# A change to a kernel

A Trainium2 kernel in raw Bass. Each change is traced through the code before it is run; then its result is given, and at the end why.

## The inputs

From the reference program:

~~~python
kernel_name = 'mk_adj_resnorm_d2_adj_r2_10c3be'
~~~

The reference program's inputs, by name, type and shape:

~~~text
x: float32 [128, 64, 384]
adj: float32 [128, 64, 64]
L0_gnn_Wq: float32 [384, 384]
L0_gnn_bq: float32 [384]
L0_gnn_Wk: float32 [384, 384]
L0_gnn_bk: float32 [384]
L0_gnn_Wv: float32 [384, 384]
L0_gnn_bv: float32 [384]
L0_gnn_beta: float32 []
L1_gnn_Wl: float32 [2, 384, 384]
L1_gnn_bl: float32 [2, 384]
L1_gnn_Ws: float32 [2, 384, 384]
L1_gnn_bs: float32 [2, 384]
L1_gnn_Wr: float32 [2, 384, 384]
L1_gnn_br: float32 [2, 384]
L1_gnn_ln_w: float32 [2, 384]
L1_gnn_ln_b: float32 [2, 384]
~~~

## The kernel

This version passes the check below. Parts that the changes do not touch are left out, as marked.

~~~python
from contextlib import ExitStack
import concourse.bass as bass
from concourse import mybir
F32 = mybir.dt.float32
F32R = mybir.dt.float32r
ALU = mybir.AluOpType
ACT = mybir.ActivationFunctionType
AX_X = mybir.AxisListType.X
B, N, D, H = 128, 64, 384, 12
HD = D // H
P = 128
KC = D // P
GRAPHS = P // N
T = 2
TOK = T * P
UNITS = B * N // TOK
ROWG = P // HD
HC = H // ROWG
PAIRS = H // 2
VW = HD + 1
NW = 9
BANK = 512
MW = D + 2
MPAD = 416
STAGES_BEFORE, STAGES_AFTER = 2, 1
PREWARM = 20
NEG = 9000000000000000.0
SCALE_ATT = float(HD) ** -0.5
SCALE_DI = float(D) ** -0.5
EPS_OUTER, EPS_INNER, EPS_SUM = 1e-5, 1e-12, 1e-10
EARLY, MID, LATE, FINAL = 2, 1, 0, -1
LEFT, RIGHT, SELF = 0, 1, 2
W_V, W_Q, W_K, W_LATE = 0, 1, 2, 3
class Step:
    def __init__(self, s):
        self.s = s
    def has(self, stage):
        return 0 <= self.s + stage < UNITS
    def unit(self, stage):
        return self.s + stage
    def slot(self, stage):
        return (self.s + stage) % 2
    def count(self, stage, per, k):
        value = (self.s + stage) * per + k
        return value if value > 0 else None
    def dma_count(self, stage):
        value = 16 * ((self.s + stage) // 2 + 1)
        return value if value > 0 else None
    def count_pair(self, stage):
        value = 32 * ((self.s + stage) // 2 + 1)
        return value if value > 0 else None
def turn(t, g):
    return g if t == 0 else 1 - g
def entries(l):
    return slice(0, T + l, 1 + l)
def need(eng, sem, value):
    if value is not None:
        eng.wait_ge(sem, value)
def steps(emit):
    for s in range(-STAGES_BEFORE, UNITS + STAGES_AFTER):
        emit(Step(s))
def resnorm_kernel(nc, x, xT, adj, adjT, w, cols, bv, vectors, out):
    ctx = ExitStack()
    with ctx:
        def sb(name, shape, dt=F32):
            return ctx.enter_context(nc.sbuf_tensor(name, shape, dt))
        def sem(name):
            return ctx.enter_context(nc.semaphore(name))
        w_hi = sb("w_hi", [P, NW, KC, D], F32R)
        w_lo = sb("w_lo", [P, NW, KC, D], F32R)
        kT = sb("kT", [P, KC, TOK])
        ident = sb("ident", [P, P])
        hlr = sb("hlr", [P, T, 2, MPAD])
        rows = sb("rows", [P, 9, D])
# ... lines 75 to 87 left out
        hT = sb("hT", [P, T, KC, P])
# ... lines 89 to 92 left out
        late = sb("late", [P, 9 * D])
        h_self = late[:, 0:2 * D].rearrange("p (t d) -> p t d", t=T)
        c0 = late[:, 2 * D:4 * D].rearrange("p (t d) -> p t d", t=T)
        c1 = late[:, 4 * D:6 * D].rearrange("p (t d) -> p t d", t=T)
        self_turned = late[:, 6 * D:7 * D]
        c = [c0, c1]
        x0_hi, x0_lo = (tile[:, :, :, :].rearrange("p t k i -> p (t k i)").rearrange("p (k n) -> p k n", k=KC)
                        for tile in (hT_hi, hT_lo))
        RAW = 3
        RAW_OF = {W_Q: 0, W_K: 1, W_V: 2}
        w_raw = [late[:, r * KC * D:(r + 1) * KC * D].rearrange("p (k d) -> p k d", k=KC)
                 for r in range(RAW)]
        columns = sb("columns", [P, 4 * KC + 1])
        bq_col, bk_col, g0_col, b0_col = (columns[:, i * KC:(i + 1) * KC] for i in range(4))
        beta_col = columns[:, 4 * KC:4 * KC + 1]
        diag_sel = sb("diag_sel", [P, N])
        minus_half = sb("minus_half", [P, T])
        bv_row = rows[:, 0, :]
        bias_row = [[rows[:, 1 + 3 * l + m, :] for m in range(3)] for l in range(2)]
# ... lines 112 to 121 left out
        def norm_tiles(name):
            return (sb(f"{name}_six", [P, T, 6]), sb(f"{name}_mv", [P, T, 2]), sb(f"{name}_var", [P, T]),
                    sb(f"{name}_rstd", [P, T]), sb(f"{name}_shift", [P, T]))
# ... lines 125 to 128 left out
        bank = [ctx.enter_context(nc.psum_tensor(f"bank{i}", [P, BANK], F32)) for i in range(8)]
        S_BANKS = bank[0:4]
        V_BANKS = [bank[3], bank[0]]
        QK_BANKS = [bank[1], bank[2], bank[2]]
        FIRST_V_BANKS = [[bank[4], bank[5]], [bank[6], bank[7]]]
        FIRST_QK_BANKS = [[bank[1], bank[2], bank[3]], [bank[1], bank[2], bank[5]]]
        FIRST_PT_BANKS = [bank[3], bank[0], bank[4]]
        PT_BANKS = [bank[3], bank[0], bank[1]]
        O_BANKS = [bank[3], bank[0]]
        H_BANKS = [bank[1], bank[2]]
        HT_BANKS = [bank[6], bank[7]]
        U_BANK = [bank[5], bank[6]]
        HLR_BANKS = [[bank[4], bank[6], bank[7], bank[5]], [bank[7], bank[4], bank[5], bank[6]]]
        AT_BANK = [bank[4], bank[7]]
        SELF_BANKS = [[bank[6], bank[7]], [bank[4], bank[5]]]
        CTX_BANKS = [[bank[5], bank[4]], [bank[6], bank[7]]]
        rows_in, bv_in, cols_in = sem("rows_in"), sem("bv_in"), sem("cols_in")
        wv_hi_set, wv_lo_set = sem("wv_hi_set"), sem("wv_lo_set")
        qk_raw_in = [sem(f"qk_raw_in{m}") for m in range(KC)]
        wqk_hi_set, wqk_lo_set = sem("wqk_hi_set"), sem("wqk_lo_set")
        raw_in = [sem(f"raw_in{r}") for r in range(RAW)]
        w_hi_set, w_lo_set = sem("w_hi_set"), sem("w_lo_set")
# ... lines 151 to 168 left out
        hT_psum = sem("hT_psum")
        hT_ready, hThi_ready, hTlo_ready = sem("hT_ready"), sem("hThi_ready"), sem("hTlo_ready")
# ... lines 171 to 182 left out
        z_ready = sem("z_ready")
        f_scaled, f_shifted, sum_ready = sem("f_scaled"), sem("f_shifted"), sem("sum_ready")
        ln2_stats, ln2_aggr, ln2_eps, ln2_rs, ln2_sh = (
            sem(n) for n in ("ln2_stats", "ln2_aggr", "ln2_eps", "ln2_rs", "ln2_sh"))
        y_ready, y_stored = sem("y_ready"), sem("y_stored")
        def v_banks(unit):
            return FIRST_V_BANKS[unit] if unit < 2 else V_BANKS
        def qk_bank(unit, m):
            return FIRST_QK_BANKS[unit][m] if unit < 2 else QK_BANKS[m]
        def pT_bank(unit, n):
            return FIRST_PT_BANKS[n] if unit == 0 else PT_BANKS[n]
        def raw_count(n):
            return 16 * (n // RAW + (1 if n % RAW == RAW_OF[W_V] else 0))
        block = ctx.enter_context(nc.Block())
        @block.sync
        def _(sp):
            def load_xT(st, ahead):
                need(sp, xlo_ready, st.count(ahead - 2, 1, 1))
                slot = st.slot(ahead)
                sp.dma_start(xT_in[:, slot], xT[st.unit(ahead)]).then_inc(xT_loaded[slot], 16)
            def load_x(st, ahead):
                slot = st.slot(ahead)
                need(sp, x_added, st.count(ahead - 2, 2, 2))
                sp.dma_start(x_in[:, slot], x[st.unit(ahead)]).then_inc(x_loaded[slot], 16)
                load_adj(st.unit(ahead))
            def load_adj(unit):
                slot = unit % 2
                sp.dma_start(adj_in[:, slot], adj[unit]).then_inc(adj_loaded[slot], 16)
                for g in range(GRAPHS):
                    half = slice(g * N, (g + 1) * N)
                    sp.dma_start(adjT_in[half, slot, :, half], adjT[unit, half]).then_inc(adjT_loaded[slot], 16)
            def raw_weight(n):
                if n in (3, 4):
                    sp.wait_ge(wqk_hi_set, 2 * KC)
                    sp.wait_ge(wqk_lo_set, 2 * KC)
                elif n == 5:
                    sp.wait_ge(wv_hi_set, KC)
                    sp.wait_ge(wv_lo_set, KC)
                else:
                    sp.wait_ge(w_hi_set, n - 5)
                    sp.wait_ge(w_lo_set, n - 5)
                sp.dma_start(w_raw[n % RAW], w[n]).then_inc(raw_in[n % RAW], 16)
            def move_v(st, stage):
                need(sp, v_staged, st.count(stage, 2, 2))
                need(sp, o_scaled, st.count(stage - 1, 2, 2))
                for g in range(GRAPHS):
                    for half in range(2):
                        src = v_stage[g * N:(g + 1) * N, :, half * PAIRS:(half + 1) * PAIRS, :]
                        dst = v_halves[half * N:(half + 1) * N, :, g, half * PAIRS * VW:(half + 1) * PAIRS * VW]
                        sp.dma_start(dst, src.rearrange("p t h d -> p t (h d)")).then_inc(v_moved, 16)
            sp.dma_start(xT_in[:, 0], xT[0]).then_inc(xT_loaded[0], 16)
            for m in range(KC):
                part = slice(m * P, (m + 1) * P)
                for n in (W_Q, W_K):
                    sp.dma_start(w_raw[RAW_OF[n]][:, :, part], w[n][:, :, part]).then_inc(qk_raw_in[m], 16)
                if m == 0:
                    sp.dma_start(columns[:, :], cols).then_inc(cols_in, 16)
            sp.dma_start(w_raw[RAW_OF[W_V]], w[W_V]).then_inc(raw_in[RAW_OF[W_V]], 16)
            sp.wait_ge(tiles_cleared, 4)
            def begin(st):
                load_adj(0)
                load_xT(st, EARLY + 1)
                sp.dma_start(bv_row, bv.partition_broadcast(P)).then_inc(bv_in, 16)
                raw_weight(3)
                raw_weight(4)
                sp.dma_start(x_in[:, 0], x[0]).then_inc(x_loaded[0], 16)
                raw_weight(5)
            def second(st):
                load_adj(1)
                sp.dma_start(x_in[:, 1], x[1]).then_inc(x_loaded[1], 16)
                move_v(st, MID)
                sp.dma_start(rows[:, 1:9, :].rearrange("p r d -> p (r d)"), vectors.partition_broadcast(P)
# ... lines 255 to 260 left out
            def step(st):
                if st.unit(EARLY) == 0:
                    begin(st)
                    return
                if st.unit(MID) == 0:
                    second(st)
                    return
                if st.has(EARLY + 1):
                    load_xT(st, EARLY + 1)
                if st.has(MID + 1):
                    load_x(st, MID + 1)
                if st.has(FINAL):
                    need(sp, y_ready, st.count(FINAL, 2, 2))
                    sp.dma_start(out[st.unit(FINAL)], c1).then_inc(y_stored, 16)
                if st.has(EARLY):
                    move_v(st, EARLY)
            steps(step)
            sp.wait_ge(y_stored, 16 * UNITS)
        @block.tensor
        def _(pe):
            def product(o, pairs, first=True, final=True):
                last = len(pairs) - 1
                for n, ((l_hi, l_lo), (r_hi, r_lo)) in enumerate(pairs):
                    nc.tensor.matmul(o, l_hi, r_hi, start=first and n == 0, stop=False)
                    nc.tensor.matmul(o, l_hi, r_lo, start=False, stop=False)
                    done = nc.tensor.matmul(o, l_lo, r_hi, start=False, stop=final and n == last)
                return done
            def weight(n, kc, lo=0, hi=D):
                return w_hi[:, n, kc, lo:hi], w_lo[:, n, kc, lo:hi]
            def x_tiles(unit):
                return (x0_hi, x0_lo) if unit == 0 else (xT_hi, xT_lo)
            def project_v(st, stage):
# ... lines 293 to 299 left out
                for t in range(T):
                    tok = slice(t * P, (t + 1) * P)
                    for kc in range(KC):
# ... lines 303 to 305 left out
                        done = product(v_banks(unit)[t][:, 0:D], [((hi[:, kc, tok], lo[:, kc, tok]), weight(W_V, kc))],
                                       first=kc == 0, final=kc == KC - 1)
                    done.then_inc(v_psum, 1)
            def project_qk(st, m):
                unit = st.unit(EARLY)
# ... lines 311 to 319 left out
                for n, wn in enumerate((W_Q, W_K)):
                    if unit == 0:
                        pe.wait_ge(wqk_hi_set, 2 * m + n + 1)
                        pe.wait_ge(wqk_lo_set, 2 * m + n + 1)
                    done = product(qk_bank(unit, m)[:, n * TOK:(n + 1) * TOK],
                                   [(weight(wn, kc, m * P, (m + 1) * P), (hi[:, kc, :], lo[:, kc, :]))
                                    for kc in range(KC)])
                done.then_inc(qk_psum, 1)
            def scores(st, stage):
                need(pe, qk_ready, st.count(stage, 6, 6))
                if st.unit(stage) >= 2:
                    need(pe, v_staged, st.count(stage, 2, 2))
                need(pe, hT_ready, st.count(stage - 1, 5, 2))
                need(pe, o_scaled, st.count(stage - 1, 2, 2))
                need(pe, pT_ready, st.count(stage - 1, 3, 3))
                for t in range(T):
                    for m in range(HC):
                        for g in range(GRAPHS):
                            tok = slice(t * P + g * N, t * P + (g + 1) * N)
                            for r in range(ROWG):
                                part = slice(r * HD, (r + 1) * HD)
                                col = (t * HC + m) * N
                                done = nc.tensor.matmul(S_BANKS[r][g * N:(g + 1) * N, col:col + N],
                                                        qT[part, m, tok], kT[part, m, tok], start=True, stop=True)
                done.then_inc(s_psum, 1)
            def transpose_probs(st):
                unit = st.unit(MID)
# ... lines 347 to 352 left out
                for t in range(T):
                    need(pe, p_ready, st.count(MID, 2, t + 1))
                    for j in range(PAIRS):
# ... lines 356 to 359 left out
                        if n % 4 == 3:
                            done.then_inc(pT_psum, 1)
            def attend(st):
                need(pe, v_moved, st.count(MID, 64, 64))
                for t in range(T):
                    need(pe, pT_ready, st.count(MID, 3, 2 + t))
                    o = O_BANKS[t][:, 0:H * VW].rearrange("p (h d) -> p h d", h=H)
                    for j in range(PAIRS):
                        h = ROWG * (j // 2) + j % 2
                        for g in range(GRAPHS):
                            v = v_halves[:, t, g, :].rearrange("p (s j d) -> p s j d", s=2, j=PAIRS)
                            done = nc.tensor.matmul(o[g * N:(g + 1) * N, h:h + 3:2, :],
                                                    pT[:, t * PAIRS + j, g * N:(g + 1) * N],
                                                    v[:, :, j, :], start=True, stop=True)
                    done.then_inc(o_psum, 1)
            def transpose_h(st):
                if st.has(EARLY):
                    need(pe, qk_ready, st.count(EARLY, 6, 6))
                need(pe, pT_ready, st.count(MID, 3, 3))
                for t in range(T):
                    need(pe, h0_ready, st.count(MID, 2, t + 1))
                    for kc in range(KC):
                        done = nc.tensor.transpose(H_BANKS[t][:, kc * P:(kc + 1) * P],
                                                   h0[:, st.slot(MID), t, kc * P:(kc + 1) * P], ident[:, :])
                    done.then_inc(hT_psum, 1)
            def transpose_z(st):
                need(pe, self_ready, st.count(LATE, 4, 2))
                need(pe, z_ready, st.count(LATE, 2, 2))
                for kc in range(KC):
                    for t in range(T):
                        at = (kc % 2) * TOK + t * P
                        done = nc.tensor.transpose(HT_BANKS[kc // 2][:, at:at + P],
                                                   c0[:, t, kc * P:(kc + 1) * P], ident[:, :])
                    if kc != 0:
                        done.then_inc(hT_psum, 1)
            def gram(st, l):
                if l == 0:
                    need(pe, self_ready, st.count(LATE, 4, 0))
                for t in range(T):
                    need(pe, hT_ready, st.count(LATE, 5, t + 1 if l == 0 else 5))
                    for kc in range(KC):
                        for g in range(GRAPHS):
                            a = hT[:, t, kc, g * N:(g + 1) * N]
                            done = nc.tensor.matmul(U_BANK[l][g * N:(g + 1) * N, t * N:(t + 1) * N], a, a,
                                                    start=kc == 0, stop=kc == KC - 1)
                done.then_inc(u_psum, 1)
            def project_h(st, l, t, m, dst):
                return product(dst[:, 0:D], [((hT_hi[:, t, kc, :], hT_lo[:, t, kc, :]), weight(W_LATE + 3 * l + m, kc))
                                             for kc in range(KC)])
# ... lines 409 to 423 left out
            def transpose_e(st, l):
                need(pe, hlr_ready, st.count(LATE, 8, 4 * l + 1))
                for t in range(T):
                    need(pe, e_ready, st.count(LATE, 4, 2 * l + t + 1))
                    done = nc.tensor.transpose(AT_BANK[l][:, t * P:(t + 1) * P],
                                               e_di[:, t].rearrange("p s k -> p (s k)"), ident[:, :])
                done.then_inc(eT_psum, 1)
            def project_self(st, l, t):
                if st.unit(LATE) == 0 and t == 0:
                    pe.wait_ge(w_hi_set, 3 + 3 * l)
                    pe.wait_ge(w_lo_set, 3 + 3 * l)
                need(pe, hlr_ready, st.count(LATE, 8, 4 * l + 2 + t))
                project_h(st, l, t, SELF, SELF_BANKS[l][t]).then_inc(self_psum, 1)
            def mix(st, l):
                need(pe, hlr_ready, st.count(LATE, 8, 4 * l + 4))
                need(pe, aT_ready, st.count(LATE, 2, l + 1))
                for m in (LEFT, RIGHT):
                    for t in range(T):
                        for g in range(GRAPHS):
                            rows_of, o = slice(g * N, (g + 1) * N), turn(t, g)
                            done = nc.tensor.matmul(CTX_BANKS[l][t][o * N:(o + 1) * N, 0:MW], aT[rows_of, t, m, rows_of],
                                                    hlr[rows_of, t, m, 0:MW], start=m == LEFT, stop=m == RIGHT)
                        if m == RIGHT:
                            done.then_inc(ctx_psum, 1)
            pe.wait_ge(mask_steps, 2)
            for n in range(PREWARM):
                nc.tensor.transpose(bank[7][:, 0:P], ident[:, :], ident[:, :])
            pe.wait_ge(consts_set, 1)
            def begin(st):
                for m in range(3):
                    project_qk(st, m)
            def second(st):
                scores(st, MID)
                project_v(st, MID)
                project_qk(st, 0)
                transpose_probs(st)
# ... lines 460 to 465 left out
            def step(st):
                late, mid, early = st.has(LATE), st.has(MID), st.has(EARLY)
                if st.unit(EARLY) == 0:
                    begin(st)
                    return
                if st.unit(MID) == 0:
                    second(st)
                    return
                if late:
                    gram(st, 0)
                    project_sides(st, 0)
                    transpose_e(st, 0)
                    project_self(st, 0, 0)
                    project_self(st, 0, 1)
                    mix(st, 0)
                if early:
                    project_v(st, EARLY)
                    project_qk(st, 0)
                    project_qk(st, 1)
                if late:
                    transpose_z(st)
                if mid:
                    transpose_probs(st)
                if early:
                    project_qk(st, 2)
                if mid:
                    attend(st)
                if late:
                    gram(st, 1)
                    project_sides(st, 1)
                    transpose_e(st, 1)
                    project_self(st, 1, 0)
                if mid:
                    transpose_h(st)
                if late:
                    project_self(st, 1, 1)
                if early:
                    scores(st, EARLY)
                if late:
                    mix(st, 1)
            steps(step)
        @block.scalar
        def _(act):
            def split_qk_weights():
                for m in range(KC):
                    part = slice(m * P, (m + 1) * P)
                    act.wait_ge(qk_raw_in[m], 32)
                    for n in (W_Q, W_K):
                        nc.scalar.activation(w_hi[:, n, :, part], w_raw[RAW_OF[n]][:, :, part], ACT.Copy
                                             ).then_inc(wqk_hi_set, 1)
            def split_v_weight():
                act.wait_ge(raw_in[RAW_OF[W_V]], 16)
                for kc in range(KC):
                    nc.scalar.activation(w_hi[:, W_V, kc], w_raw[RAW_OF[W_V]][:, kc], ACT.Copy).then_inc(wv_hi_set, 1)
            def scale_bq():
                act.wait_ge(cols_in, 16)
                nc.scalar.mul(bq_col, bq_col, SCALE_ATT).then_inc(bq_scaled, 1)
            def split_weight(n):
                act.wait_ge(raw_in[n % RAW], raw_count(n))
                nc.scalar.activation(w_hi[:, n], w_raw[n % RAW], ACT.Copy).then_inc(w_hi_set, 1)
            def split_x(st):
                slot = st.slot(EARLY)
# ... lines 528 to 532 left out
                hi = x0_hi if st.unit(EARLY) == 0 else xT_hi
                nc.scalar.activation(hi[:, :, :], xT_in[:, slot], ACT.Copy).then_inc(xhi_ready, 1)
            def take_qk(st, m):
                if st.unit(EARLY) == 0 and m == 0:
                    act.wait_ge(bq_scaled, 1)
                need(act, qk_psum, st.count(EARLY, 3, m + 1))
                need(act, s_psum, st.count(MID, 1, 1))
                held = qk_bank(st.unit(EARLY), m)
                nc.scalar.activation(qT[:, m, :], held[:, 0:TOK], ACT.Identity,
                                     bias=bq_col[:, m:m + 1], scale=SCALE_ATT).then_inc(qk_ready, 1)
                nc.scalar.activation(kT[:, m, :], held[:, TOK:2 * TOK], ACT.Identity,
                                     bias=bk_col[:, m:m + 1]).then_inc(qk_ready, 1)
            def exp_scores(st, t):
                need(act, s_shifted, st.count(MID, 2, t + 1))
                nc.scalar.activation(probs[:, t], probs[:, t], ACT.Exp).then_inc(p_ready, 1)
            def take_pT(st):
                need(act, o_psum, st.count(MID - 1, 2, 2))
                for n in range(3):
                    need(act, pT_psum, st.count(MID, 3, n + 1))
                    nc.scalar.activation(pT[:, 4 * n:4 * n + 4, :].rearrange("p j q -> p (j q)"),
                                         pT_bank(st.unit(MID), n)[:, :], ACT.Copy).then_inc(pT_ready, 1)
            def take_hT(st):
                need(act, u_psum, st.count(MID, 2, 0))
                need(act, hTlo_ready, st.count(MID, 4, 0))
                for t in range(T):
                    need(act, hT_psum, st.count(MID, 4, t + 1))
                    nc.scalar.activation(hT[:, t], H_BANKS[t][:, 0:D].rearrange("p (k i) -> p k i", k=KC), ACT.Copy
                                         ).then_inc(hT_ready, 1)
            def split_hT(st):
                need(act, hT_ready, st.count(MID, 5, 2))
                for t in range(T):
                    need(act, self_psum, st.count(MID, 4, t + 1 - 2))
                    nc.scalar.activation(hT_hi[:, t], hT[:, t], ACT.Copy).then_inc(hThi_ready, 1)
            def take_zT(st):
                need(act, u_psum, st.count(LATE, 2, 1))
                for kc in range(KC):
                    need(act, hT_psum, st.count(LATE, 4, 3 if kc < 2 else 4))
                    at = (kc % 2) * TOK
                    nc.scalar.activation(hT[:, :, kc, :],
                                         HT_BANKS[kc // 2][:, at:at + TOK].rearrange("p (t i) -> p t i", t=T),
                                         ACT.Relu, bias=b0_col[:, kc:kc + 1], scale=g0_col[:, kc:kc + 1]
                                         ).then_inc(hT_ready, 1)
            def split_zT(st):
                need(act, self_psum, st.count(LATE, 4, 2))
                need(act, hTlo_ready, st.count(LATE, 4, 2))
                need(act, hT_ready, st.count(LATE, 5, 5))
                for t in range(T):
                    nc.scalar.activation(hT_hi[:, t], hT[:, t], ACT.Copy).then_inc(hThi_ready, 1)
            def exp_gram(st, l):
                need(act, u_bias_ready, st.count(LATE, 2, l + 1))
                need(act, eT_psum, st.count(LATE, 2, l))
                need(act, dz_ready, st.count(LATE, 2, l))
                for t in range(T):
                    nc.scalar.activation(e_di[:, t], U_BANK[l][:, t * N:(t + 1) * N].unsqueeze(1).to_broadcast([P, 2, N]),
                                         ACT.Exp, bias=u_bias[:, t:t + 1], scale=SCALE_DI,
                                         accum_out=z_di[:, t:t + 1]).then_inc(e_ready, 1)
            def scale_self(st, l):
                need(act, diag_ready, st.count(LATE, 2, l + 1))
                need(act, self_ready, st.count(LATE, 4, 2 * l + 1))
                nc.scalar.activation(h_self[:, 0], h_self[:, 0], ACT.Copy, scale=diag[:, 0:1]).then_inc(self_scaled, 1)
            def scale_turned(st, l):
                need(act, ctx_ready[1 - l], st.count(LATE - 1 + l, 2, 2))
                need(act, self_ready, st.count(LATE, 4, 2 * l + 2))
                for g in range(GRAPHS):
                    rows_of, o = slice(g * N, (g + 1) * N), turn(1, g)
                    nc.scalar.activation(self_turned[o * N:(o + 1) * N], h_self[rows_of, 1], ACT.Copy,
                                         scale=diag[rows_of, 1:2]).then_inc(self_scaled, 1)
            def normalize(st, stage, tile, rstd, shift, s_shift, ready):
                need(act, s_shift, st.count(stage, 1, 1))
                for t in range(T):
                    nc.scalar.activation(tile(t), tile(t), ACT.Identity, bias=shift[:, t:t + 1],
                                         scale=rstd[:, t:t + 1]).then_inc(ready, 1)
            def normalize_inner(st):
                need(act, ln1_sh, st.count(LATE, 1, 1))
                for t in range(T):
                    nc.scalar.activation(c0[:, t], c0[:, t], ACT.Identity, bias=ln1_shift[:, t:t + 1],
                                         scale=ln1_rstd[:, t:t + 1]).then_inc(z_ready, 1)
            def normalize_h(st):
                slot = st.slot(MID)
                normalize(st, MID, lambda t: h0[:, slot, t], ln0_rstd, ln0_shift, ln0_sh, h0_ready)
            def begin(st):
                split_x(st)
                split_qk_weights()
                scale_bq()
                take_qk(st, 0)
                split_v_weight()
                take_qk(st, 1)
                take_qk(st, 2)
            def second(st):
                split_x(st)
                split_weight(3)
                split_weight(4)
                exp_scores(st, 0)
                exp_scores(st, 1)
                take_pT(st)
                take_qk(st, 0)
                split_weight(5)
                take_qk(st, 1)
                split_weight(6)
                take_qk(st, 2)
                normalize_h(st)
                take_hT(st)
                split_hT(st)
                split_weight(7)
                split_weight(8)
            def step(st):
                late, mid, early, final = st.has(LATE), st.has(MID), st.has(EARLY), st.has(FINAL)
                if st.unit(EARLY) == 0:
                    begin(st)
                    return
                if st.unit(MID) == 0:
                    second(st)
                    return
                if early:
                    split_x(st)
                if late:
                    exp_gram(st, 0)
                    scale_self(st, 0)
                    scale_turned(st, 0)
                if mid:
                    exp_scores(st, 0)
                if late:
                    normalize_inner(st)
                if mid:
                    exp_scores(st, 1)
                if early:
                    take_qk(st, 0)
                    take_qk(st, 1)
                if late:
                    take_zT(st)
                if mid:
                    take_pT(st)
                if late:
                    split_zT(st)
                if early:
                    take_qk(st, 2)
                if late:
                    exp_gram(st, 1)
                if final:
                    normalize(st, FINAL, lambda t: c1[:, t], ln2_rstd, ln2_shift, ln2_sh, y_ready)
                if mid:
                    normalize_h(st)
                    take_hT(st)
                if late:
                    scale_self(st, 1)
                if mid:
                    split_hT(st)
                if late:
                    scale_turned(st, 1)
            steps(step)
        @block.vector
        def _(dve):
            def split_x0():
                dve.wait_ge(xhi_ready, 1)
                dve.wait_ge(xT_loaded[0], 16)
                nc.vector.tensor_tensor(x0_lo, xT_in[:, 0], x0_hi.bitcast(F32), ALU.subtract).then_inc(xlo_ready, 1)
            def split_qk_weights():
                for m in range(KC):
                    part = slice(m * P, (m + 1) * P)
                    dve.wait_ge(qk_raw_in[m], 32)
                    for i, n in enumerate((W_Q, W_K)):
                        dve.wait_ge(wqk_hi_set, 2 * m + i + 1)
                        nc.vector.tensor_tensor(w_lo[:, n, :, part], w_raw[RAW_OF[n]][:, :, part],
                                                w_hi[:, n, :, part].bitcast(F32), ALU.subtract).then_inc(wqk_lo_set, 1)
            def split_v_weight():
                dve.wait_ge(raw_in[RAW_OF[W_V]], 16)
                for kc in range(KC):
                    dve.wait_ge(wv_hi_set, kc + 1)
                    nc.vector.tensor_tensor(w_lo[:, W_V, kc], w_raw[RAW_OF[W_V]][:, kc], w_hi[:, W_V, kc].bitcast(F32),
                                            ALU.subtract).then_inc(wv_lo_set, 1)
            def split_weight(n):
                dve.wait_ge(w_hi_set, n - 2)
                dve.wait_ge(raw_in[n % RAW], raw_count(n))
                nc.vector.tensor_tensor(w_lo[:, n], w_raw[n % RAW], w_hi[:, n].bitcast(F32),
                                        ALU.subtract).then_inc(w_lo_set, 1)
            def stats(st, stage, per, k, src, src_sem, six, mv, s_six, s_mv):
                for t in range(T):
                    need(dve, src_sem, st.count(stage, per, k + t + 1))
                    nc.vector.bn_stats(six[:, t], src(t)).then_inc(s_six, 1)
                for t in range(T):
                    need(dve, s_six, st.count(stage, per, k + t + 1))
                    nc.vector.bn_aggr(mv[:, t], six[:, t]).then_inc(s_mv, 1)
            def shift(st, stage, mv, rstd, out, s_rstd, s_out, per=1, k=1):
                need(dve, s_rstd, st.count(stage, per, k))
                nc.vector.scalar_tensor_tensor(out=out[:, :], in0=mv[:, :, 0], scalar=-1.0, in1=rstd[:, :],
                                               op0=ALU.mult, op1=ALU.mult).then_inc(s_out, 1)
            def stage_v(st, stage):
                if st.unit(stage) == 0:
                    dve.wait_ge(bv_in, 16)
                    dve.wait_ge(tiles_cleared, 4)
                need(dve, v_moved, st.count(stage - 1, 64, 64))
                for t in range(T):
                    need(dve, v_psum, st.count(stage, 2, t + 1))
                    nc.vector.tensor_tensor(v_stage[:, t, :, 0:HD],
                                            v_banks(st.unit(stage))[t][:, 0:D].rearrange("p (h d) -> p h d", h=H),
                                            bv_row.rearrange("p (h d) -> p h d", h=H), ALU.add
                                            ).then_inc(v_staged, 1)
            def make_add(st):
                slot = st.slot(EARLY)
                need(dve, adj_loaded[slot], st.dma_count(EARLY))
                if st.unit(EARLY) == 0:
                    dve.wait_ge(cols_in, 16)
                nc.vector.tensor_scalar(score_mask[:, :, :], adj_in[:, slot, 0:T], 0.0, -NEG, ALU.is_le, ALU.mult
                                        ).then_inc(mask_ready, 1)
                need(dve, mask_ready, st.count(EARLY, 1, 1))
                nc.vector.scalar_tensor_tensor(out=score_add[:, :, :], in0=adj_in[:, slot, 0:T], scalar=beta_col,
                                               in1=score_mask[:, :, :], op0=ALU.mult, op1=ALU.add
                                               ).then_inc(add_ready, 1)
            def mask_scores(st, lo, hi):
                need(dve, s_psum, st.count(MID, 1, 1))
                need(dve, add_ready, st.count(MID, 1, 1))
                need(dve, pT_psum, st.count(MID - 1, 3, 3))
                add = score_add[:, :, :].unsqueeze(2).to_broadcast([P, T, HC, N])
                for r in range(lo, hi):
                    nc.vector.tensor_tensor(probs[:, :, :, r % 2, r // 2, :],
                                            S_BANKS[r][:, 0:T * HC * N].rearrange("p (t m k) -> p t m k", t=T, m=HC),
                                            add, ALU.add).then_inc(s_masked, 1)
            def max_scores(st, t):
                need(dve, s_masked, st.count(MID, 4, 4))
                nc.vector.tensor_reduce(row_max[:, t * H:(t + 1) * H],
                                        probs[:, t].rearrange("p m r s k -> p (m r s) k"), AX_X, ALU.max
                                        ).then_inc(max_ready, 1)
            def heads_out(st):
                for t in range(T):
                    need(dve, o_psum, st.count(MID, 2, t + 1))
                    o = O_BANKS[t][:, 0:H * VW].rearrange("p (h d) -> p h d", h=H)
                    nc.vector.reciprocal(r_sum[:, t, :], o[:, :, HD]).then_inc(r_sum_ready, 1)
                    need(dve, r_sum_ready, st.count(MID, 2, t + 1))
                    nc.vector.tensor_tensor(h0[:, st.slot(MID), t, :].rearrange("p (h d) -> p h d", h=H),
                                            o[:, :, 0:HD], r_sum[:, t, :].unsqueeze(2).to_broadcast([P, H, HD]),
                                            ALU.mult).then_inc(o_scaled, 1)
            def stats_outer(st):
                slot = st.slot(MID)
                stats(st, MID, 2, 0, lambda t: h0[:, slot, t], x_added, ln0_six, ln0_mv, ln0_stats, ln0_aggr)
                need(dve, ln0_aggr, st.count(MID, 2, 2))
                nc.vector.tensor_scalar(ln0_var[:, :], ln0_mv[:, :, 1], EPS_OUTER, None, ALU.add
                                        ).then_inc(ln0_eps, 1)
            def hT_low(st):
                for t in range(T):
                    need(dve, hThi_ready, st.count(MID, 4, t + 1))
                    nc.vector.tensor_tensor(hT_lo[:, t], hT[:, t], hT_hi[:, t].bitcast(F32), ALU.subtract
                                            ).then_inc(hTlo_ready, 1)
            def zT_low(st):
                need(dve, hT_ready, st.count(LATE, 5, 5))
                for t in range(T):
                    need(dve, hThi_ready, st.count(LATE, 4, 2 + t + 1))
                    nc.vector.tensor_tensor(hT_lo[:, t], hT[:, t], hT_hi[:, t].bitcast(F32), ALU.subtract
                                            ).then_inc(hTlo_ready, 1)
            def max_gram(st, l):
                need(dve, u_psum, st.count(LATE, 2, l + 1))
                nc.vector.tensor_reduce(u_max[:, :], U_BANK[l][:, 0:T * N].rearrange("p (t k) -> p t k", t=T),
                                        AX_X, ALU.max).then_inc(u_max_ready, 1)
                need(dve, u_max_ready, st.count(LATE, 2, l + 1))
                nc.vector.tensor_scalar(u_bias[:, :], u_max[:, :], -SCALE_DI, None, ALU.mult
                                        ).then_inc(u_bias_ready, 1)
# ... lines 788 to 799 left out
            def sides_bias(st, l, t, m):
                need(dve, hlr_psum, st.count(LATE, 8, 4 * l + 2 * t + m + 1))
                need(dve, ctx_psum, st.count(LATE, 4, 2 * l))
                nc.vector.tensor_tensor(hlr[:, t, m, 0:D], HLR_BANKS[l][2 * t + m][:, 0:D], bias_row[l][m], ALU.add
                                        ).then_inc(hlr_ready, 1)
            def mask_aT(st, l):
                slot = st.slot(LATE)
                need(dve, ctx_psum, st.count(LATE, 4, 2 * l))
                need(dve, eT_psum, st.count(LATE, 2, l + 1))
                nc.vector.tensor_tensor(aT[:, :, :, :],
                                        AT_BANK[l][:, 0:T * P].rearrange("p (t i) -> p t i", t=T).unsqueeze(2)
                                        .to_broadcast([P, T, 2, P]),
                                        adj_side[:, slot, entries(l)], ALU.mult).then_inc(aT_ready, 1)
            def self_bias(st, l):
                for t in range(T):
                    need(dve, self_psum, st.count(LATE, 4, 2 * l + t + 1))
                    nc.vector.tensor_tensor(h_self[:, t], SELF_BANKS[l][t][:, 0:D], bias_row[l][SELF], ALU.add
                                            ).then_inc(self_ready, 1)
            def make_ctx(st, stage, l):
                need(dve, dz_ready, st.count(stage, 2, l + 1))
                if l == 1:
                    need(dve, y_stored, st.count(stage - 1, 16, 16))
                need(dve, ctx_psum, st.count(stage, 4, 2 * l + 1))
                nc.vector.tensor_tensor(den[:, l, 0:1], CTX_BANKS[l][0][:, D:D + 1], dz[:, 0:1], ALU.add
                                        ).then_inc(den_ready, 1)
                need(dve, self_scaled, st.count(stage, 6, 3 * l + 1))
                nc.vector.tensor_tensor(c[l][:, 0], CTX_BANKS[l][0][:, 0:D], h_self[:, 0], ALU.add
                                        ).then_inc(ctx_ready[l], 1)
                need(dve, ctx_psum, st.count(stage, 4, 2 * l + 2))
                for g in range(GRAPHS):
                    rows_of, o = slice(g * N, (g + 1) * N), turn(1, g)
                    turned = slice(o * N, (o + 1) * N)
                    nc.vector.tensor_tensor(den[turned, l, 1:2], CTX_BANKS[l][1][turned, D:D + 1], dz[rows_of, 1:2], ALU.add
                                            ).then_inc(den_ready, 1)
                need(dve, self_scaled, st.count(stage, 6, 3 * l + 3))
                nc.vector.tensor_tensor(c[l][:, 1], CTX_BANKS[l][1][:, 0:D], self_turned, ALU.add
                                        ).then_inc(ctx_ready[l], 1)
# ... lines 837 to 868 left out
            def begin(st):
                split_x0()
                split_qk_weights()
                split_v_weight()
                make_add(st)
            def second(st):
                mask_scores(st, 0, 4)
                max_scores(st, 0)
                max_scores(st, 1)
                stage_v(st, MID)
                split_weight(3)
                split_weight(4)
                make_add(st)
                heads_out(st)
                split_weight(5)
                stats_outer(st)
                shift(st, MID, ln0_mv, ln0_rstd, ln0_shift, ln0_rs, ln0_sh)
                stage_v(st, EARLY)
                hT_low(st)
                split_weight(6)
                split_weight(7)
            def step(st):
                late, mid, early, final = st.has(LATE), st.has(MID), st.has(EARLY), st.has(FINAL)
                if st.unit(EARLY) == 0:
                    begin(st)
                    return
                if st.unit(MID) == 0:
                    second(st)
                    return
                if final:
                    make_ctx(st, FINAL, 1)
                if late:
                    max_gram(st, 0)
                if mid:
                    mask_scores(st, 0, 4)
                if late:
                    sides_bias(st, 0, 0, LEFT)
                    take_diag(st, 0)
                    sides_bias(st, 0, 0, RIGHT)
                    sides_bias(st, 0, 1, LEFT)
                    sides_bias(st, 0, 1, RIGHT)
                    mask_aT(st, 0)
                    if st.unit(LATE) == 0:
                        split_weight(8)
                    self_bias(st, 0)
                if mid:
# ... lines 915 to 957 left out
            def then(ins):
                made[0] += 1
                ins.then_inc(mask_steps, 1)
                pool.wait_ge(mask_steps, made[0])
# ... lines 962 to 975 left out
            def split_x(st):
                need(pool, xhi_ready, st.count(EARLY, 1, 1))
                slot = st.slot(EARLY)
                need(pool, xT_loaded[slot], st.dma_count(EARLY))
                nc.gpsimd.tensor_tensor(xT_lo[:, :, :], xT_in[:, slot], xT_hi[:, :, :].bitcast(F32), ALU.subtract
                                        ).then_inc(xlo_ready, 1)
# ... lines 982 to 996 left out
            def shift_scores(st, t):
                need(pool, max_ready, st.count(MID, 2, t + 1))
                s = probs[:, t].rearrange("p m r s k -> p (m r s) k")
                nc.gpsimd.tensor_tensor(s, s, row_max[:, t * H:(t + 1) * H].unsqueeze(2).to_broadcast([P, H, N]),
                                        ALU.subtract).then_inc(s_shifted, 1)
            def add_x(st):
                slot = st.slot(MID)
                need(pool, x_loaded[slot], st.dma_count(MID))
                for t in range(T):
                    need(pool, o_scaled, st.count(MID, 2, t + 1))
                    nc.gpsimd.tensor_tensor(h0[:, slot, t], h0[:, slot, t], x_in[:, slot, t], ALU.add
                                            ).then_inc(x_added, 1)
            def inverse_root(st, stage, per, k, s_eps, var, rstd, s_rstd):
                need(pool, s_eps, st.count(stage, per, k))
                nc.gpsimd.tensor_tensor(rstd[:, :], var[:, :], minus_half[:, :], ALU.pow).then_inc(s_rstd, 1)
            def step(st):
                late, mid, early, final = st.has(LATE), st.has(MID), st.has(EARLY), st.has(FINAL)
                if early and not st.unit(EARLY) == 0:
                    split_x(st)
                if mid:
                    split_adj(st)
                if mid:
                    shift_scores(st, 0)
                if late:
                    inverse_root(st, LATE, 1, 1, ln1_eps, ln1_var, ln1_rstd, ln1_rs)
                if mid:
                    shift_scores(st, 1)
                if final:
                    inverse_root(st, FINAL, 1, 1, ln3_eps, ln3_var, ln3_rstd, ln3_rs)
                    inverse_root(st, FINAL, 1, 1, ln2_eps, ln2_var, ln2_rstd, ln2_rs)
                if mid:
                    add_x(st)
                if mid:
                    inverse_root(st, MID, 1, 1, ln0_eps, ln0_var, ln0_rstd, ln0_rs)
            steps(step)
_SHAPE = (B, N, D)
def kernel(x, adj, L0_gnn_Wq, L0_gnn_bq, L0_gnn_Wk, L0_gnn_bk, L0_gnn_Wv, L0_gnn_bv, L0_gnn_beta,
# ... lines 1034 to 1039 left out
    Wv, bv = by_half(np.asarray(L0_gnn_Wv)), by_half(np.asarray(L0_gnn_bv))
    weights = [Wv, np.asarray(L0_gnn_Wq), np.asarray(L0_gnn_Wk)]
    for l in range(2):
        weights += [np.asarray(m)[l].T for m in (L1_gnn_Wl, L1_gnn_Wr, L1_gnn_Ws)]
    x, adj = np.asarray(x), np.asarray(adj)
    with_turned = lambda a: np.concatenate([a, a[:, 1:2, ::-1]], axis=1)
    column = lambda a: f(np.asarray(a).reshape(KC, P).T)
    ln_w, ln_b = np.asarray(L1_gnn_ln_w), np.asarray(L1_gnn_ln_b)
    arrays = {
        "x": f(x.reshape(UNITS, T, P, D).transpose(0, 2, 1, 3)),
        "xT": f(x.reshape(UNITS, TOK, KC, P).transpose(0, 3, 2, 1)),
        "adj": f(with_turned(adj.reshape(UNITS, T, GRAPHS, N, N)).transpose(0, 2, 3, 1, 4).reshape(UNITS, P, T + 1, N)),
        "adjT": f(with_turned(adj.reshape(UNITS, T, GRAPHS, N, N)).transpose(0, 2, 4, 1, 3).reshape(UNITS, P, T + 1, N)),
        "w": f(np.stack([m.reshape(KC, P, D).transpose(1, 0, 2) for m in weights])),
        "cols": f(np.concatenate([column(a) for a in (L0_gnn_bq, L0_gnn_bk, ln_w[0], ln_b[0])]
                                 + [np.broadcast_to(np.asarray(L0_gnn_beta), (P, 1))], axis=1)),
        "bv": f(bv),
        "vectors": f(np.concatenate([np.asarray(m)[l] for l in range(2) for m in (L1_gnn_bl, L1_gnn_br, L1_gnn_bs)]
                                    + [ln_w[1], ln_b[1]])),
    }
    nc = bacc.Bacc("TRN2", target_bir_lowering=False, num_devices=1)
    args = {k: nc.dram_tensor(f"in_{k}", a.shape, F32, kind="ExternalInput").ap() for k, a in arrays.items()}
    out = nc.dram_tensor("out", (UNITS, P, T, D), F32, kind="ExternalOutput").ap()
    resnorm_kernel(nc, out=out, **args)
    r = run_bass_kernel_spmd(nc, [{f"in_{k}": a for k, a in arrays.items()}], core_ids=[0])
    return r.results[0]["out"].transpose(0, 2, 1, 3).reshape(_SHAPE)
~~~

## The check

Each version is built for the chip and then run in the instruction-level simulator with its race detector on. The run must end, and the outputs must be finite and agree with the reference within bounds. A version can fail by a data race, a semaphore race, a deadlock, NaN or inf, wrong values, a read of memory that it has not written, or a refusal by the build. The simulator fills memory that was never written with NaN and refuses most reads of bytes that still belong to an earlier tile.

## Change 1, to the kernel above

~~~diff
--- before.py
+++ after.py
@@ -23,7 +23,7 @@
 MW = D + 2
 MPAD = 416
 STAGES_BEFORE, STAGES_AFTER = 2, 1
-PREWARM = 20
+PREWARM = 10
 NEG = 9000000000000000.0
 SCALE_ATT = float(HD) ** -0.5
 SCALE_DI = float(D) ** -0.5
@@ -59,7 +59,7 @@
 def steps(emit):
     for s in range(-STAGES_BEFORE, UNITS + STAGES_AFTER):
         emit(Step(s))
-def resnorm_kernel(nc, x, xT, adj, adjT, w, cols, bv, vectors, out):
+def resnorm_kernel(nc, x, xT, adj, adjT, w, w_qk, cols, bv, vectors, out):
     ctx = ExitStack()
     with ctx:
         def sb(name, shape, dt=F32):
@@ -99,7 +99,8 @@
         x0_hi, x0_lo = (tile[:, :, :, :].rearrange("p t k i -> p (t k i)").rearrange("p (k n) -> p k n", k=KC)
                         for tile in (hT_hi, hT_lo))
         RAW = 3
-        RAW_OF = {W_Q: 0, W_K: 1, W_V: 2}
+        RAW_OF = {W_V: 2}
+        qk_raw = late[:, 0:2 * KC * D].rearrange("p (m n k c) -> p m n k c", m=KC, n=2, k=KC)
         w_raw = [late[:, r * KC * D:(r + 1) * KC * D].rearrange("p (k d) -> p k d", k=KC)
                  for r in range(RAW)]
         columns = sb("columns", [P, 4 * KC + 1])
@@ -136,6 +137,7 @@
         PT_BANKS = [bank[3], bank[0], bank[1]]
         O_BANKS = [bank[3], bank[0]]
         H_BANKS = [bank[1], bank[2]]
+        FIRST_H_BANKS = [bank[5], bank[4]]
         HT_BANKS = [bank[6], bank[7]]
         U_BANK = [bank[5], bank[6]]
         HLR_BANKS = [[bank[4], bank[6], bank[7], bank[5]], [bank[7], bank[4], bank[5], bank[6]]]
@@ -189,6 +191,8 @@
             return FIRST_V_BANKS[unit] if unit < 2 else V_BANKS
         def qk_bank(unit, m):
             return FIRST_QK_BANKS[unit][m] if unit < 2 else QK_BANKS[m]
+        def h_bank(unit, t):
+            return FIRST_H_BANKS[t] if unit == 0 else H_BANKS[t]
         def pT_bank(unit, n):
             return FIRST_PT_BANKS[n] if unit == 0 else PT_BANKS[n]
         def raw_count(n):
@@ -232,9 +236,7 @@
                         sp.dma_start(dst, src.rearrange("p t h d -> p t (h d)")).then_inc(v_moved, 16)
             sp.dma_start(xT_in[:, 0], xT[0]).then_inc(xT_loaded[0], 16)
             for m in range(KC):
-                part = slice(m * P, (m + 1) * P)
-                for n in (W_Q, W_K):
-                    sp.dma_start(w_raw[RAW_OF[n]][:, :, part], w[n][:, :, part]).then_inc(qk_raw_in[m], 16)
+                sp.dma_start(qk_raw[:, m], w_qk[m]).then_inc(qk_raw_in[m], 16)
                 if m == 0:
                     sp.dma_start(columns[:, :], cols).then_inc(cols_in, 16)
             sp.dma_start(w_raw[RAW_OF[W_V]], w[W_V]).then_inc(raw_in[RAW_OF[W_V]], 16)
@@ -329,7 +331,8 @@
                 need(pe, qk_ready, st.count(stage, 6, 6))
                 if st.unit(stage) >= 2:
                     need(pe, v_staged, st.count(stage, 2, 2))
-                need(pe, hT_ready, st.count(stage - 1, 5, 2))
+                if st.unit(stage) >= 2:
+                    need(pe, hT_ready, st.count(stage - 1, 5, 2))
                 need(pe, o_scaled, st.count(stage - 1, 2, 2))
                 need(pe, pT_ready, st.count(stage - 1, 3, 3))
                 for t in range(T):
@@ -379,7 +382,7 @@
                 for t in range(T):
                     need(pe, h0_ready, st.count(MID, 2, t + 1))
                     for kc in range(KC):
-                        done = nc.tensor.transpose(H_BANKS[t][:, kc * P:(kc + 1) * P],
+                        done = nc.tensor.transpose(h_bank(st.unit(MID), t)[:, kc * P:(kc + 1) * P],
                                                    h0[:, st.slot(MID), t, kc * P:(kc + 1) * P], ident[:, :])
                     done.then_inc(hT_psum, 1)
             def transpose_z(st):
@@ -447,7 +450,7 @@
                             done.then_inc(ctx_psum, 1)
             pe.wait_ge(mask_steps, 2)
             for n in range(PREWARM):
-                nc.tensor.transpose(bank[7][:, 0:P], ident[:, :], ident[:, :])
+                nc.tensor.matmul(bank[7][:, 0:P], ident[:, :], ident[:, :], start=True, stop=True)
             pe.wait_ge(consts_set, 1)
             def begin(st):
                 for m in range(3):
@@ -509,10 +512,9 @@
             def split_qk_weights():
                 for m in range(KC):
                     part = slice(m * P, (m + 1) * P)
-                    act.wait_ge(qk_raw_in[m], 32)
-                    for n in (W_Q, W_K):
-                        nc.scalar.activation(w_hi[:, n, :, part], w_raw[RAW_OF[n]][:, :, part], ACT.Copy
-                                             ).then_inc(wqk_hi_set, 1)
+                    act.wait_ge(qk_raw_in[m], 16)
+                    for i, n in enumerate((W_Q, W_K)):
+                        nc.scalar.activation(w_hi[:, n, :, part], qk_raw[:, m, i], ACT.Copy).then_inc(wqk_hi_set, 1)
             def split_v_weight():
                 act.wait_ge(raw_in[RAW_OF[W_V]], 16)
                 for kc in range(KC):
@@ -556,7 +558,7 @@
                 need(act, hTlo_ready, st.count(MID, 4, 0))
                 for t in range(T):
                     need(act, hT_psum, st.count(MID, 4, t + 1))
-                    nc.scalar.activation(hT[:, t], H_BANKS[t][:, 0:D].rearrange("p (k i) -> p k i", k=KC), ACT.Copy
+                    nc.scalar.activation(hT[:, t], h_bank(st.unit(MID), t)[:, 0:D].rearrange("p (k i) -> p k i", k=KC), ACT.Copy
                                          ).then_inc(hT_ready, 1)
             def split_hT(st):
                 need(act, hT_ready, st.count(MID, 5, 2))
@@ -628,11 +630,11 @@
                 take_qk(st, 0)
                 split_weight(5)
                 take_qk(st, 1)
-                split_weight(6)
                 take_qk(st, 2)
                 normalize_h(st)
                 take_hT(st)
                 split_hT(st)
+                split_weight(6)
                 split_weight(7)
                 split_weight(8)
             def step(st):
@@ -689,10 +691,10 @@
             def split_qk_weights():
                 for m in range(KC):
                     part = slice(m * P, (m + 1) * P)
-                    dve.wait_ge(qk_raw_in[m], 32)
+                    dve.wait_ge(qk_raw_in[m], 16)
                     for i, n in enumerate((W_Q, W_K)):
                         dve.wait_ge(wqk_hi_set, 2 * m + i + 1)
-                        nc.vector.tensor_tensor(w_lo[:, n, :, part], w_raw[RAW_OF[n]][:, :, part],
+                        nc.vector.tensor_tensor(w_lo[:, n, :, part], qk_raw[:, m, i],
                                                 w_hi[:, n, :, part].bitcast(F32), ALU.subtract).then_inc(wqk_lo_set, 1)
             def split_v_weight():
                 dve.wait_ge(raw_in[RAW_OF[W_V]], 16)
@@ -880,13 +882,11 @@
                 split_weight(4)
                 make_add(st)
                 heads_out(st)
-                split_weight(5)
                 stats_outer(st)
                 shift(st, MID, ln0_mv, ln0_rstd, ln0_shift, ln0_rs, ln0_sh)
+                split_weight(5)
                 stage_v(st, EARLY)
                 hT_low(st)
-                split_weight(6)
-                split_weight(7)
             def step(st):
                 late, mid, early, final = st.has(LATE), st.has(MID), st.has(EARLY), st.has(FINAL)
                 if st.unit(EARLY) == 0:
@@ -899,6 +899,9 @@
                     make_ctx(st, FINAL, 1)
                 if late:
                     max_gram(st, 0)
+                if st.unit(LATE) == 0:
+                    split_weight(6)
+                    split_weight(7)
                 if mid:
                     mask_scores(st, 0, 4)
                 if late:
@@ -1051,6 +1054,7 @@
         "adj": f(with_turned(adj.reshape(UNITS, T, GRAPHS, N, N)).transpose(0, 2, 3, 1, 4).reshape(UNITS, P, T + 1, N)),
         "adjT": f(with_turned(adj.reshape(UNITS, T, GRAPHS, N, N)).transpose(0, 2, 4, 1, 3).reshape(UNITS, P, T + 1, N)),
         "w": f(np.stack([m.reshape(KC, P, D).transpose(1, 0, 2) for m in weights])),
+        "w_qk": f(np.stack([m.reshape(KC, P, KC, P).transpose(2, 1, 0, 3) for m in weights[W_Q:W_K + 1]], axis=2)),
         "cols": f(np.concatenate([column(a) for a in (L0_gnn_bq, L0_gnn_bk, ln_w[0], ln_b[0])]
                                  + [np.broadcast_to(np.asarray(L0_gnn_beta), (P, 1))], axis=1)),
         "bv": f(bv),
~~~

### Trace

1. Hunks in order.
- `PREWARM` 20 to 10.
- `resnorm_kernel` gains the DRAM input `w_qk`.
- `RAW_OF` keeps only `W_V: 2`. New view `qk_raw` over `late[:, 0:2 * KC * D]`.
- New `FIRST_H_BANKS = [bank[5], bank[4]]` and `h_bank(unit, t)`, used for unit 0.
- SP: one DMA per `m` from `w_qk[m]` into `qk_raw[:, m]`, giving `qk_raw_in[m]` 16.
- `scores`: the `hT_ready` wait now applies only for units >= 2.
- `transpose_h` and `take_hT` use `h_bank`.
- Prewarm becomes a matmul into bank 7.
- ACT and DVE `split_qk_weights` wait for 16 and read `qk_raw[:, m, i]`.
- ACT `second`: `split_weight(6)` moves behind `split_hT`.
- DVE: `split_weight(5)` moves behind `shift`; 6 and 7 move to the step with `unit(LATE) == 0`, behind `max_gram(st, 0)`.
- Host: builds `w_qk`.

2. Layout of `w_qk`. Each 384x384 weight goes `reshape(KC, P, KC, P)` = (k, p, m, c), then `transpose(2, 1, 0, 3)` = (m, p, k, c). Stacking two on axis 2 gives (m, p, n, k, c). `weights[W_Q:W_K + 1]` is `weights[1:3]`, so n=0 is Wq and n=1 is Wk. On chip 2304 columns split as m=3, n=2, k=3, c=128. `w_qk[m]` is [128,2,3,128], as is `qk_raw[:, m]`. The old data was w[n][p, k, m*128+c], the same value. The name reaches the kernel through `**args`. Values and shapes agree.

3. Semaphore count. Formerly two DMAs per `m` gave 32; now one gives 16, and both readers wait 16. One DMA per semaphore, so a full count means landed data, which is the completion rule in the Trainium skill's DMA page. Both engines' operands are [128,3,128] on each side.

4. Does `qk_raw` meet another writer? It fills `late` columns 0 to 2303, exactly the old `w_raw[0]` and `w_raw[1]`; `w_raw[2]` starts at 2304. `raw_weight(3)` overwrites 0:1152, now holding all of m=0 and half of m=1. It waits `wqk_hi_set` and `wqk_lo_set` >= 2*KC = 6, i.e. all six splits on each engine. This wait covers every block.

5. `RAW_OF` users: `raw_count` uses only `RAW_OF[W_V]`; the V load and splits use `W_V`. n=3 gives 16 on `raw_in[0]`, n=5 gives 32 on `raw_in[2]`, n=8 gives 48. All unchanged and reached.

6. Prewarm. The operands are the same `ident` after the same `mask_steps` wait, fp32 SBUF to a 128-column fp32 PSUM output. Bank 7's next printed user in time is unit 1's V product, with `first=kc == 0` as start on the same engine. Nothing reads the prewarm result, and matmuls complete in program order. Legal.

7. Bank 5 for h of unit 0, t=0. Prior uses: V of unit 0 (`FIRST_V_BANKS[0][1]`) and Q/K m=2 of unit 1 (`FIRST_QK_BANKS[1][2]`). `transpose_h` waits `qk_ready` count(EARLY,6,6) = 12, so ACT has finished reading `take_qk` m=2 of unit 1. The V reader precedes that product; the wait guarding it lies in partly left-out `project_qk`, which is unchanged. The order of `second` on the tensor engine is partly left out too, but were `transpose_h` issued before `project_qk(st, 2)` the 12 could never arrive, in the passing code either.

8. Bank 4 for t=1. Prior uses: V of unit 0, then `FIRST_PT_BANKS[2]`. `transpose_h` waits `pT_ready` 3, and ACT's third increment is the copy out of bank 4. This closes the reader. Width is 3*128 = 384 of 512 columns.

9. Who writes banks 5 and 4 afterwards? At s=0, `gram(st, 0)` writes bank 5 and for t=0 waits `hT_ready` 1. With t=0 mapped to bank 5, that increment is precisely the copy out of bank 5. Had the list been [4, 5], this would be a race. The t=1 gram waits 2, which frees bank 4 before `project_sides` writes `HLR_BANKS[0][0]` = bank 4. ACT reading bank 4 while bank 5 is written is no same-bank access.

10. Dropped wait in `scores`. Unit 0: count(-1,5,2) was -3, hence None, so nothing is lost. Unit 1: the old wait of 2 protected H banks 1 and 2, which unit 0 no longer uses. Scores write banks 0 to 3. Banks 1 and 2 held Q/K of unit 1: `qk_ready` 12 closes them. Banks 3 and 0 held pT and O of unit 0: `pT_ready` 3 and `o_scaled` 2 close them. Unit 2 still waits `hT_ready` 7, as unit 1 uses banks 1 and 2 for h. Did something lean on the wait transitively? `gram` carries its own `hT_ready` waits, and `take_qk` of unit 2 waits `s_psum` 2. No printed dependence is lost.

11. `hT_hi` and `hT_lo` alias unit 0's x tiles. `split_hT` still waits `hT_ready` 2, behind `hT_psum`, behind `transpose_h`, which comes after `project_v(st, MID)` on the tensor queue. `h0_ready` needs `o_scaled`, so attention precedes too. Closed.

12. Weight splits. ACT order is still 3,4,5,6,7,8 and DVE order 3,4,5,6,7,8, so `w_hi_set >= n - 2` (4 for n=6, 5 for n=7) and the increments keep their meaning. SP's rule for n=6,7,8 needs both counters at 1, 2, 3; none needs split 6. Does the later DVE split 5 close a cycle? It follows `shift`, which needs `ln0_rs`, `x_added`, `o_scaled`, `v_moved`. `x[0]` and `move_v(st, MID)` are issued by SP before the left-out lines of `second`, where loads 6 to 8 must sit. Raw 5 is in `begin`. Pool's unit-1 xT and `adj_loaded` also come from `begin`. No cycle.

13. ACT ends `second` with 6, 7, 8: it needs raw 8, thus `w_lo_set` 3, which DVE reaches without needing ACT's 6. DVE at s=0: `max_gram` needs `u_psum` 1; `gram(st, 0)` is PE's first item of that step and takes no w wait in the printed lines. Then splits 6 and 7 find ACT's increments. `project_sides` has left-out waits; layer 0 uses weights 3 and 4, layer 1 uses 6 and 7. Printed `project_self` waits 3 and 6, the 6 served by `split_weight(8)`, still behind 7 on DVE.

14. Are raw 6 and 7 overwritten before the delayed reads? Columns 0:1152 meet `h_self` and half of `c0`; 1152:2304 meet the rest of `c0` and `c1`. `self_bias` first writes `h_self`, behind its `self_psum` wait; PE's `project_self` waited `hlr_ready` 2 before that, which `sides_bias` on DVE raises after splits 6 and 7, and split 6 waited for ACT's. `make_ctx` writes `c0` and `c1` later still. `self_turned` (2304:2688, raw 8) is written by ACT after `self_ready` 2, behind `split_weight(8)`. No overlap in time.

15. V of unit 1 in banks 6 and 7: `stage_v(st, EARLY)` still precedes `hT_low` on DVE, so chains through `hTlo_ready` keep covering those reads. It also sits behind split 5 as before.

16. Weighing: data, counts, banks and queue orders all close in the printed lines. The riskiest new access is h of unit 0 in bank 5 against the gram write; `need(pe, hT_ready, st.count(LATE, 5, t + 1 if l == 0 else 5))` closes it. Residual doubt lies in the unseen waits of `second` and `project_sides`. The forecast is a pass.

Verdict before the run: it passes the check (chance of passing: 90 in 100).

### Result

The version passed the check. It also gave the right result on a Trainium2 chip.

## Why change 1 passed

A near version failed with a data race:

~~~text
PsumBankConflict: PSUM bank conflict (core 0): PE WRITE(bank5) and the earlier Activation READ(bank5) both use PSUM bank 5, partitions 0-31, and nothing orders them: the earlier instruction is Activation instruction #36 and engine PE is only synchronized with Activation instructions through #35.
Prior Instruction I-12871 : ACT Activation wait:S[hT_psum]>=2 out=[dt.float32@hT_set+384:[[768, 128], [1, 384]]] in=[dt.float32@bank5_set:[[512, 128], [1, 384]], 0, 1, 0] func=ActivationFunctionType.Copy  update:S[hT_ready]++1
[cut]
~~~

From that version to this one:

~~~diff
--- before.py
+++ after.py
@@ -138,5 +138,5 @@
         O_BANKS = [bank[3], bank[0]]
         H_BANKS = [bank[1], bank[2]]
-        FIRST_H_BANKS = [bank[4], bank[5]]
+        FIRST_H_BANKS = [bank[5], bank[4]]
         HT_BANKS = [bank[6], bank[7]]
         U_BANK = [bank[5], bank[6]]
~~~

The easiest place to break was the new home of unit 0's transposed h. `take_hT` copies `h_bank(unit, t)` for t=0, then t=1, and each copy adds one to `hT_ready`. At s=0 the tensor engine starts with `gram(st, 0)`, which writes `U_BANK[0]` = `bank[5]` after only `hT_ready` 1 for t=0. `FIRST_H_BANKS = [bank[5], bank[4]]` makes that first increment the copy out of bank 5. `bank[4]` is read second. Gram's t=1 wait for `hT_ready` 2 covers it before `project_sides`, whose `HLR_BANKS[0][0]` is `bank[4]`.

The near version had `[bank[4], bank[5]]`. Its message shows Activation #36, waiting `hT_psum` >= 2 and writing `hT_set+384`, which is the t=1 copy, now reading bank 5. PE is synchronized only through #35, the t=0 copy. The shown part of the message does not name the PE write by id. Gram's t=0 matmuls fit it: they write bank 5 after only `hT_ready` 1. They write columns 0 to 63 of the bank, which lie inside the 384 columns that the copy reads. Disjoint columns would not have helped, as the rule is per bank and 32-partition quadrant. The Trainium skill's PSUM page states this, and the message applies it at partitions 0-31.

The shortened `hT_ready` wait in `scores` holds because unit 0's h no longer lies in `H_BANKS`, and unit 2 still waits for 7. The delayed splits 6 and 7 stay ahead of `self_bias` on the vector queue.

The trace in hindsight. The forecast was right. Step 9 decided it: it paired gram's first wait, `hT_ready` 1, with the copy out of bank 5. It also named `[4, 5]` as a race, which the near version's message confirms. Recounted and correct are 12 for `qk_ready` (step 7), None, 2 and 7 for `hT_ready` (step 10), 4 and 5 for `w_hi_set` (step 12), and the `late` columns 1152, 2304 and 2688 (steps 4 and 14). One detail in step 12 is inexact: unit 1's `adj_loaded` comes from `load_adj(1)`, the first line of SP's `second`, and only unit 0's comes from `begin`. The conclusion of no cycle stands, since that load has no wait in front of it in `second`. Steps 7, 12 and 13 rested partly on left-out lines: the rest of `second`, where loads 6 to 8 stand, and the waits in `project_qk` and `project_sides`. The simulator pass settles those doubts for the checker, and the separate chip run gave the right result. The near version on a chip: not run.

To carry over. When tiles are moved to other PSUM banks, match each bank's reader to the exact count that the bank's next writer waits for. Where that writer waits for only the first of two copies, the shared bank must be the one copied first.
